# A change to a kernel

A Trainium2 kernel in raw Bass. Each change is traced through the code before it is run; then its result is given, and at the end why.

## The inputs

From the reference program:

~~~python
kernel_name = 'mk_gps_d1_gnn_r8_5b1157'
~~~

The reference program's inputs, by name, type and shape:

~~~text
x: float32 [1250, 768]
src: int32 [40000]
dst: int32 [40000]
edge_type_3: int32 [40000]
L0_gnn_W1: float32 [3, 768, 768]
L0_gnn_q1: float32 [768, 4]
L0_gnn_k1: float32 [768, 4]
L0_gnn_b1: float32 [768]
L0_gnn_W2: float32 [3, 768, 768]
L0_gnn_q2: float32 [768, 1]
L0_gnn_k2: float32 [768, 1]
L0_gnn_b2: float32 [768]
L0_mix_W_qkv: float32 [768, 2304]
L0_mix_b_qkv: float32 [2304]
L0_mix_W_out: float32 [768, 768]
L0_mix_b_out: float32 [768]
L0_ffn_weight_t: int8 [768, 768]
L0_ffn_bias: float32 [768]
~~~

## The kernel

This version passes the check below. Parts that the changes do not touch are left out, as marked.

~~~python
from contextlib import ExitStack
import concourse.bass as bass
from concourse import mybir
F32 = mybir.dt.float32
F16 = mybir.dt.float16
BF16 = mybir.dt.bfloat16
I32 = mybir.dt.int32
I8 = mybir.dt.int8
U16 = mybir.dt.uint16
ALU = mybir.AluOpType
ACT = mybir.ActivationFunctionType
AX = mybir.AxisListType
ds = bass.ds
P = 128
N = 1250
D = 768
E = 40000
R = 3
H = 4
HD = D // H
K6 = D // P
NB = -(-N // P)
NPAD = NB * P
# ... lines 24 to 31 left out
ET = 125
NT = E // ET
CW = 384
# ... lines 35 to 41 left out
NRG = 4
ROWS = ((0, 4), (4, 8), (8, NB))
RG = NPAD // NRG
# ... lines 45 to 56 left out
WT_TILES = 2 * R * K6
PW = 25
PRE = 6
PM = 3 * K6
# ... lines 61 to 66 left out
TM = 3
# ... lines 68 to 74 left out
def build(nc, x, src, dst, et, W1, q1, k1, b1, W2, q2, k2, b2, Wqkv, bqkv, Wo, bo, wf, bf, W1t, W2t, out):
    ctx = ExitStack()
    with ctx:
# ... lines 78 to 88 left out
        def place(name, shape, dt, offset):
            return nc.alloc_sbuf_tensor_at(name, shape, dt, offset=base + KEEP + -(-offset // 32) * 32)
        ident = keep("ident", [P, P], F32, 4)
        ident16 = keep("ident16", [P, P], F16, 2)
        identb = keep("identb", [P, P], BF16, 2)
        pat = keep("pat", [P, QN], U16, 2)
        iota_l = keep("iota_l", [P, P], F16, 2)
# ... lines 96 to 110 left out
        wqk_hi = keep("wqk_hi", [P, K6, 2 * R * H], F16, 2)
        wqk_lo = keep("wqk_lo", [P, K6, 2 * R * H], F16, 2)
        wqk2_hi = keep("wqk2_hi", [P, K6, 2 * R], F16, 2)
        wqk2_lo = keep("wqk2_lo", [P, K6, 2 * R], F16, 2)
        codeT = keep("codeT", [P, NTP], F32, 4)
        sloT = keep("sloT", [P, NTP], F32, 4)
        zrow = keep("zrow", [P, 8], F16, 2)
        bcol = keep("bcol", [P, K6], F32, 4)
        bres = keep("bres", [P, K6], F32, 4)
        bsplit = keep("bsplit", [P, 3, K6], BF16, 2)
        ocol = keep("ocol", [P, K6], F32, 4)
        o2col = keep("o2col", [P, K6], F32, 4)
        osplit = keep("osplit", [P, 3, K6], BF16, 2)
        bq1 = keep("bq1", [P, K6], F32, 4)
        nbq = keep("nbq", [P, K6], F32, 4)
        bone = keep("bone", [2 * 3, P], BF16, 2)
        assert used[0] <= base + KEEP, used
        xt_hi = place("xt_hi", [P, K6, NPAD], F16, 0)
        xt_lo = place("xt_lo", [P, K6, NPAD], F16, 15360)
        wst = [place(f"wst{j}", [P, K6, CW], F32, 30720 + 9216 * j) for j in range(2)]
        w_hi = [place(f"w_hi{j}", [P, K6, CW], F16, 49152 + 4608 * j) for j in range(2)]
        w_lo = [place(f"w_lo{j}", [P, K6, CW], F16, 58368 + 4608 * j) for j in range(2)]
        X = place("X", [P, NB, D], F32, 67584)
        KF = place("KF", [P, NB, D], F32, 98304)
        V = place("V", [P, NB, K6, P + 1], F32, 129024)
        QF = place("QF", [P, K6, NPAD], F32, 98304)
        nmr = place("nmr", [P, 4, 1], F32, 172800)
        xn = [place(f"xn{j}", [P, D], F32, 159984 + 3072 * j) for j in range(2)]
        ev_t = [place(f"ev_t{j}", [P, CW], F32, 166400 + 1536 * j) for j in range(2)]
        ev_m = [place(f"ev_m{j}", [P, CW], F32, 169600 + 1536 * j) for j in range(2)]
        yt_hi = place("yt_hi", [P, K6, NPAD], F16, 159984)
        yt_lo = place("yt_lo", [P, K6, NPAD], F16, 159984 + 15360)
        q_m = [place(f"q_m{j}", [P, RG], F32, 70656 + 1280 * j) for j in range(NRG)]
# ... lines 144 to 164 stand in the diff
        cb = [place(f"cb{j}", [P, QN], U16, 185344 + 1280 * j) for j in range(2)]
        cc_ = [place(f"cc{j}", [P, QN], U16, 145408 + 1280 * j) for j in range(2)]
        ev = [place(f"ev{j}", [P, CW], F32, 67584 + 1536 * j) for j in range(2)]
        ev2 = [place(f"ev2_{j}", [P, 2, CW], F16, 67584 + 1536 * j) for j in range(2)]
        hn = [place(f"hn{j}", [P, NDB, CW], F32, 72288 + 15360 * j) for j in range(2)]
        kq2 = place("kq2", [2 * R, NPAD], F32, 82944)
# ... lines 171 to 211 left out
        b1_bc = place("b1_bc", [P, D], F32, 69216)
        x2 = [place(f"x2_{r}", [P, NB, XR2], F16, (70784, 0, 30784)[r]) for r in range(R)]
# ... lines 214 to 216 left out
        ph2 = [place(f"ph2_{j}", [P, GW + 4], F16, 194112 + 512 * j) for j in range(2)]
        pl2 = [place(f"pl2_{j}", [P, GW + 4], F16, 195136 + 512 * j) for j in range(2)]
        ot = [place(f"ot{j}", [P, D], F32, (67712, 196160)[j]) for j in range(2)]
        ac = [place(f"ac{j}", [P, D], F32, 61568 + 3072 * j) for j in range(2)]
# ... lines 221 to 239 left out
        ps = ctx.enter_context(nc.psum_tensor("ps", [P, 8, 512], F32))
# ... lines 241 to 257 left out
        ob_d = scratch("ob_d", (3, D), BF16)
        def sub(t, i):
            v = t[:, ds(i, 1)]
            if len(v.shape) == 2:
                return v
            names = "abcd"[:len(v.shape) - 2]
            return v.rearrange(f"p o {' '.join(names)} -> p (o {names[0]}) {' '.join(names[1:])}")
        consts_done = sem("consts_done")
        x_in = [sem(f"x_in{p}") for p in range(NB // 2)]
        bias_in = sem("bias_in")
# ... lines 268 to 272 left out
        ln_done = sem("ln_done")
# ... lines 274 to 285 left out
        kvd_done = sem("kvd_done")
        q_done = sem("q_done")
        q_mm = sem("q_mm")
        q_ee = sem("q_ee")
        q_out = sem("q_out")
# ... lines 291 to 298 left out
        qk_ready = sem("qk_ready")
        wt_in = [sem(f"wt_in{j}") for j in range(6)]
        wt_hi_done = sem("wt_hi_done")
        wt_lo_done = sem("wt_lo_done")
# ... lines 303 to 373 left out
        ob_io = sem("ob_io")
# ... lines 375 to 388 left out
        def weights_free(eng, c):
            if c < C_Q:
                eng.wait_ge(g_done, NB * (c + 1))
            elif c < C_O:
                eng.wait_ge(q_done, 3 * NRG * (c - C_Q + 1))
# ... lines 394 to 407 left out
        W_K, W_V, W_S, W_Q = 0, NB, 3 * NB, 3 * NB + 3
        QW = 3
# ... lines 410 to 424 left out
        C_Q, C_O, C_X = 4, 6, 8
# ... lines 426 to 457 left out
        def store_h(sp, h, parts=(0, 1)):
# ... lines 459 to 487 left out
        def _(sp):
# ... lines 489 to 493 left out
            for a, arr in enumerate((src, dst, et)):
# ... lines 495 to 497 left out
            sp.dma_start(bk_bc[:, :], bqkv[D:3 * D].unsqueeze(0).to_broadcast([P, 2 * D])).then_inc(bias_in, 16)
            sp.dma_start(bq_col[:, :], bqkv[0:D].rearrange("(k p) -> p k", p=P), allow_slow_non_contiguous=True).then_inc(bias_in, 16)
# ... lines 500 to 509 left out
            sp.wait_ge(tab_io, 16)
            sp.dma_start(tabrow[:, :], tab_d[:, :]).then_inc(tab_io, 16)
            chunk_load(3)
            for i0, i1 in ((0, 1), (1, NB // 2)):
                with sp.Fori(i0, i1) as ii:
                    for u in range(2):
# ... lines 516 to 521 stand in the diff
                        for u in range(2):
                            store_window(sp, W_V + 2 * (c * (NB // 2) + ii) + u, cb, u)
                    if i0 == 0:
                        chunk_load(5 + c)
# ... lines 526 to 546 stand in the diff
            for q in range(K6):
                for u in range(QW):
                    for t in ((0, 1), (2, 3), (4,), (5,))[u] if QW == 4 else ((0, 1), (2, 3), (4, 5))[u]:
                        wq_load(6 * q + t + 6)
                    store_window(sp, W_Q + QW * q + u, cc_, (QW * q + u) % 2)
                if q == 0:
                    sp.wait_ge(ob_io, 16)
                    sp.dma_start(orow[:, :], ob_d[:, :]).then_inc(ob_io, 16)
                if q == 1:
                    chunk_load(7)
            for i in range(NB):
                for w in block_windows(i):
                    store_window(sp, w, cc_, (w - W_Q) % 2)
            sp.wait_ge(y_lo, 2 * NB)
            sp.wait_ge(wt_used, WT_TILES)
            sp.wait_ge(ct_out[0], 16 * 31 + 16)
            sp.wait_ge(ct_out[1], 16 * 29 + 16)
            load_windows(sp, 0, 2, 0)
            for n in range(4):
                load_o(sp, n)
            load_windows(sp, 2, 8, 1)
            sp.wait_ge(kr_out, len(ROWS))
# ... lines 569 to 628 left out
            sp.dma_start(b1_bc[:, :], b1.unsqueeze(0).to_broadcast([P, D])).then_inc(b1_in, 16)
# ... lines 630 to 668 left out
            for m in range(2 * R):
# ... lines 670 to 676 left out
                def block_pair(m, ii):
# ... lines 678 to 687 left out
                    if m == M2_0 + 3:
                        for u in range(2):
                            b = 2 * ii + u
                            sp.dma_start(x2[0][:, ds(b, 1), 0:2 * D], x2_d[0, ds(b, 1), :, :].rearrange("b p n -> p b n")).then_inc(x2_in[0], 16)
# ... lines 692 to 705 left out
            for r in range(1, R):
                sp.dma_start(x2[r][:, :, 0:2 * D], x2_d[r].rearrange("b p n -> p b n")).then_inc(x2_in[r], 16)
# ... lines 708 to 733 left out
        def _(pool):
# ... lines 735 to 763 left out
            def rstd_part(j, n, mean_var, out, rows=P):
                pool.wait_ge(mv_done, n + 1)
                pool.tensor_tensor(vare[0:rows, j, :], mean_var[0:rows, 1:2], cst[0:rows, 0:1], ALU.add).then_inc(vare_done, 1)
                pool.wait_ge(vare_done, n + 1)
                pool.tensor_tensor(out[0:rows, :], vare[0:rows, j, :], cst[0:rows, 1:2], ALU.pow).then_inc(rstd_done, 1)
            for n in range(NB):
                j = n % 4
                pool.wait_ge(mv_done, n + 1)
                if n >= 4:
                    pool.wait_ge(ln_done, n - 3)
# ... lines 774 to 780 left out
            pool.wait_ge(qk_ready, 64)
            pool.tensor_scalar(qkn[:, :, :, :], qkn[:, :, :, :], SPLIT, None, ALU.mult).then_inc(qk_ready, 1)
            pool.tensor_scalar(qkn2[:, :, :], qkn2[:, :, :], SPLIT, None, ALU.mult).then_inc(qk_ready, 1)
            pool.wait_ge(qk_ready, 66)
            pool.tensor_copy(qk[:, :, 0, :].rearrange("p k (t h) -> p k t h", t=2), qkn[:, :, :, :]).then_inc(qk_ready, 1)
            pool.tensor_copy(qk2[:, :, 0, :], qkn2[:, :, :]).then_inc(qk_ready, 1)
            pool.wait_ge(qk_ready, 68)
            pool.tensor_tensor(qk[:, :, 1, :].rearrange("p k (t h) -> p k t h", t=2), qkn[:, :, :, :], qk[:, :, 0, :].rearrange("p k (t h) -> p k t h", t=2), ALU.subtract).then_inc(qk_ready, 1)
            pool.tensor_tensor(qk2[:, :, 1, :], qkn2[:, :, :], qk2[:, :, 0, :], ALU.subtract).then_inc(qk_ready, 1)
            pool.wait_ge(bias_in, 80)
            pool.tensor_tensor(ocol[:, :], ocol[:, :], o2col[:, :], ALU.add).then_inc(ob_step, 1)
            pool.tensor_tensor(bq1[:, :], bq_col[:, :], ones[:, 0:K6], ALU.add)
            pool.tensor_tensor(nbq[:, :], cst[:, 4:4 + K6], bq_col[:, :], ALU.subtract).then_inc(bq_done, 1)
            pool.memset(one3[:, :], 1.0)
            pool.wait_ge(ob_step, 1)
            pool.tensor_copy(osplit[:, 0, :], ocol[:, :]).then_inc(ob_step, 1)
            pool.wait_ge(ob_step, 2)
            pool.tensor_tensor(o2col[:, :], ocol[:, :], osplit[:, 0, :], ALU.subtract).then_inc(ob_step, 1)
            pool.wait_ge(ob_step, 3)
            pool.tensor_copy(osplit[:, 1, :], o2col[:, :]).then_inc(ob_step, 1)
            pool.wait_ge(ob_step, 4)
            pool.tensor_tensor(ocol[:, :], o2col[:, :], osplit[:, 1, :], ALU.subtract).then_inc(ob_step, 1)
            pool.wait_ge(ob_step, 5)
            pool.tensor_copy(osplit[:, 2, :], ocol[:, :]).then_inc(ob_step, 1)
            pool.tensor_copy(bsplit[:, 0, :], bcol[:, :]).then_inc(bf_step, 1)
            pool.wait_ge(bf_step, 1)
            pool.tensor_tensor(bres[:, :], bcol[:, :], bsplit[:, 0, :], ALU.subtract).then_inc(bf_step, 1)
# ... lines 808 to 810 left out
            pool.tensor_tensor(bcol[:, :], bres[:, :], bsplit[:, 1, :], ALU.subtract).then_inc(bf_step, 1)
            pool.wait_ge(bf_step, 4)
            pool.tensor_copy(bsplit[:, 2, :], bcol[:, :]).then_inc(bf_step, 1)
# ... lines 814 to 835 left out
            pool.memset(xt_lo[:, :, ND:NPAD], 0.0).then_inc(pad_done, 1)
# ... lines 837 to 849 left out
            for r in range(1, R):
                pool.memset(x2[r][:, :, 2 * D:2 * D + 1], 1.0).then_inc(one_done, 1)
# ... lines 852 to 864 left out
        def _(act):
            def w_hi_part(c):
# ... lines 867 to 869 left out
                act.activation(w_hi[c % 2][:, :, :], wst[c % 2][:, :, :], ACT.Copy).then_inc(w_hi_done, 1)
            for p in range(NB // 2):
                for j in range(2):
                    n = 2 * p + j
                    act.wait_ge(nmr_done, 2 * n + 2)
                    act.activation(xn[j][:, :], X[:, n, :], ACT.Identity, bias=nmr[:, n % 4, :], scale=rstd[:, n % 4, :]).then_inc(ln_done, 1)
                for j in range(2):
                    for hf in range(2):
                        i = 2 * p + j
                        act.wait_ge(tr_done, 2 * i + hf + 1)
                        act.activation(xt_hi[:, 3 * hf:3 * hf + 3, i * P:(i + 1) * P],
# ... lines 881 to 890 left out
            for c in range(2):
                with act.Fori(0, NB // 2) as ii:
                    for j in range(2):
# ... lines 894 to 896 left out
                        act.activation(ev_m[j][:, :], ev_t[j][:, :], ACT.Relu, scale=-1.0).then_inc(kv_m, 1)
                        act.wait_ge(kv_m, n + 1)
                        act.activation(ev_m[j][:, :], ev_m[j][:, :], ACT.Exp, scale=-1.0).then_inc(kv_e, 1)
# ... lines 900 to 902 left out
            for c in range(2):
                with act.Fori(0, NB // 2) as ii:
# ... lines 905 to 910 left out
            def late_out(w):
                k = w - W_Q
                window_out(w, 6, cc_, k % 2, k // 2 + 3 * NB // 2 + (1 if k % 2 else 2))
            def wt_high(t):
                act.wait_ge(wt_in[t % 6], 16 * (t // 6 + 1))
# ... lines 916 to 938 stand in the diff
                for hf in range(2):
                    act.wait_ge(y_tr, 2 * i + hf + 1)
                    act.activation(yt_hi[:, 3 * hf:3 * hf + 3, i * P:(i + 1) * P], ps[:, 2 + hf, 0:3 * P].rearrange("p (k n) -> p k n", k=3),
                                   ACT.Copy).then_inc(y_hi, 1)
                for w in block_windows(i):
                    late_out(w)
                if i == 2:
                    act.wait_ge(wt_used, WT_TILES)
                    act.activation(wqk_s[:, :, :], ps[:, 4, 0:K6 * 4 * R * H].rearrange("p (k s n) -> p k s n", k=K6, s=2)[:, :, 1, :], ACT.Copy, scale=SPLIT ** -2).then_inc(wqk_step, 1)
                    act.activation(wqk2_s[:, :, :], ps[:, 5, 0:K6 * 4 * R].rearrange("p (k s n) -> p k s n", k=K6, s=2)[:, :, 1, :], ACT.Copy, scale=SPLIT ** -2).then_inc(wqk_step, 1)
# ... lines 949 to 952 left out
            for g, (b0, b1) in enumerate(ROWS):
# ... lines 954 to 956 left out
            act.activation(kcol_leak[:, :, :], kcol[:, :, R * H:2 * R * H], ACT.Copy, scale=0.2).then_inc(kl_done, 1)
# ... lines 958 to 975 left out
            def mask(w):
# ... lines 977 to 983 left out
                act.activation(mt[w % 2][:, :, :].rearrange("p a (u k) -> p u a k", u=2),
                               CT[:, 2 * w:2 * w + 2, :, :, :].rearrange("p u a r d -> p u a (r d)"),
                               ACT.Relu, bias=cst[:, 3:4], scale=BIG).then_inc(mt_done, 1)
# ... lines 987 to 1005 left out
            for n in range(S1 // PM, NE):
# ... lines 1007 to 1011 left out
                if 0 <= j < 2:
                    act.activation(tb[j][:, :], qbc[0][:, 1, :], ACT.Exp, bias=kcol_leak[:, j, 0:1]).then_inc(y_exp, 1)
                elif 2 <= j < 4:
                    act.activation(vb_f[j - 2][:, :], qbc[0][:, 0, :], ACT.Exp, bias=kcol[:, j - 2, R * H:R * H + 1]).then_inc(x_done, 1)
            def head_tail(h, step):
                b0, b1 = PARTS[step // 3]
                if step % 3 == 0:
                    act.wait_ge(hm_step, 2 * h + step // 3 + 1)
                    if h >= 1:
                        act.wait_ge(hf_done, 2 * h)
                    act.activation(he_e[0:DB, b0:b1, :], he_m[0:DB, b0:b1, :], ACT.Relu, scale=-1.0).then_inc(hx_step, 1)
                elif step % 3 == 1:
                    act.wait_ge(hx_step, 6 * h + step)
                    act.activation(he_e[0:DB, b0:b1, :], he_e[0:DB, b0:b1, :], ACT.Exp, scale=-1.0).then_inc(hx_step, 1)
                else:
                    act.activation(he[0:DB, b0:b1, 0:HD], he_m[0:DB, b0:b1, :], ACT.Relu).then_inc(hx_step, 1)
# ... lines 1028 to 1035 left out
            def pair(i, ss, sums_of=None):
                a, n = i % R * H + i // R, i * NB + 2 * ss
                for j in range(2):
                    act.wait_ge(v_step, n + j + 1)
                    act.activation(tb[j][:, :], qbc[i % 2][:, 1, :], ACT.Exp, bias=sub(kcol_leak, 2 * ss + j)[:, a:a + 1]).then_inc(y_exp, 1)
                if sums_of is not None:
                    head_sums(sums_of)
                for j in range(2):
                    act.wait_ge(p_done, n + j + 1)
                    act.activation(vb[j][:, :], qbc[i % 2][:, 0, :], ACT.Exp, bias=sub(kcol, 2 * ss + j)[:, R * H + a:R * H + a + 1]).then_inc(x_done, 1)
# ... lines 1046 to 1079 left out
            act.activation(kcol_leak[:, :, 0:R], kcol[:, :, R:2 * R], ACT.Copy, scale=0.2).then_inc(kl_done, 1)
# ... lines 1081 to 1087 left out
            def exp_v(g, r, ss):
                n = U2 + (g * R + r) * NB + 2 * ss
                for j in range(2):
                    act.wait_ge(v_step, V2_0 + 2 * (n - U2 + j) + 2)
                    act.activation(v2[j][:, :], v2[j][:, :], ACT.Exp).then_inc(x_done, 1)
# ... lines 1093 to 1098 left out
            for m in range(2 * R):
                c = C_2 + m + 1
                if 1 <= m < 2 * R - 1:
                    with act.Fori(0, 3) as ii:
# ... lines 1103 to 1105 left out
                        act.activation(w_hi[c % 2][:, ds(2 * ii, 2), :], wst[c % 2][:, ds(2 * ii, 2), :], ACT.Copy).then_inc(w_hi_done, 1)
# ... lines 1107 to 1126 left out
            for g in range(NG):
                for r in range(R):
# ... lines 1129 to 1131 left out
                    else:
                        for ss in range(NB // 2):
                            exponentials2(g, r, ss)
                            if 1 <= ss <= 3:
                                act.wait_ge(wf_in, 16)
                                k2 = slice(2 * ss - 2, 2 * ss)
# ... lines 1138 to 1149 left out
        def _(dve):
# ... lines 1151 to 1155 left out
            def tables(k):
                if k == 0:
# ... lines 1158 to 1162 left out
                    dve.scalar_tensor_tensor(e_key[0:rest, 2, :], e_flt[0:rest, 2, 1, :], 3.0, e_flt[0:rest, 2, 2, :], ALU.mult, ALU.add).then_inc(e_step, 1)
# ... lines 1164 to 1211 left out
                elif k == 4:
# ... lines 1213 to 1217 left out
                    dve.tensor_scalar(tab[:, 6:7], tab[:, 5:6], TF + 1.0, TM // 2 - float(TF), ALU.max, ALU.add).then_inc(e_base, 1)
                    dve.wait_ge(e_base, 3)
                    dve.tensor_scalar(tab[:, 7:8], tab[:, 6:7], 1.0 / TM, MAGIC, ALU.mult, ALU.add).then_inc(e_base, 1)
# ... lines 1221 to 1234 left out
            def lo_half(i, j, hf):
                dve.wait_ge(th_done, 2 * i + hf + 1)
                dve.tensor_tensor(xt_lo[:, 3 * hf:3 * hf + 3, ds(i * P, P)],
                                  ps[:, 4 * (i // 2 % 2) + 2 * j + hf, 0:3 * P].rearrange("p (k n) -> p k n", k=3),
                                  xt_hi[:, 3 * hf:3 * hf + 3, ds(i * P, P)], ALU.subtract).then_inc(tl_done, 1)
# ... lines 1240 to 1256 left out
            def one_hots(w, tile0, count, first):
# ... lines 1258 to 1264 left out
                with dve.Fori(0, count) as jj:
                    n1 = dve.snap(first + jj + 1)
                    t0 = dve.snap(nc.s_assert_within(tf + TM * jj + TF, TF, NTP - TM, skip_runtime_bounds_check_because="tile0 + TF + TM * count <= NTP for every window of the table"))
                    more, more_slots = codeT[0:ET, ds(t0, TM)], sloT[0:ET, ds(t0, TM)]
# ... lines 1269 to 1272 left out
            def w_lo_part(c):
# ... lines 1274 to 1277 left out
                dve.tensor_tensor(w_lo[c % 2][:, :, :], wst[c % 2][:, :, :], w_hi[c % 2][:, :, :], ALU.subtract).then_inc(w_lo_done, 1)
            def count_part(w):
                one_hots(w, *window(dve, w))
            def k_sum(c, n, j):
                dve.wait_ge(g_done, n + 1)
                dve.wait_ge(kv_out, n + 1)
                dve.tensor_tensor(ev_t[j][:, :], ps[:, 6 + j, 0:CW], bk_bc[:, c * CW:(c + 1) * CW], ALU.add).then_inc(g_free, 1)
            def k_part(c, n, j, k_block):
                dve.wait_ge(kv_e, n + 1)
                dve.scalar_tensor_tensor(k_block[:, c * CW:(c + 1) * CW], ev_t[j][:, :], 0.0, ev_m[j][:, :], ALU.max, ALU.add).then_inc(kv_out, 1)
# ... lines 1288 to 1291 left out
            dve.wait_ge(bias_in, 32)
            for p in range(NB // 2):
# ... lines 1294 to 1301 left out
                if p == 3:
                    dve.wait_ge(tab_io, 32)
                    dve.wait_ge(pat_done, 1)
                    count_part(0)
            for i0, i1 in ((0, 1), (1, NB // 2)):
                with dve.Fori(i0, i1) as ii:
                    for j in range(2):
                        of_w = window(dve, W_K + 2 * ii + j + 1)
                        k_sum(1, NB + 2 * ii + j, j)
                        one_hots(W_K + 2 * ii + j + 1, *of_w)
                    for j in range(2):
                        k_part(1, NB + 2 * ii + j, j, sub(KF, 2 * ii + j))
                if i0 == 0:
                    w_lo_part(2)
            for c in range(2):
                for i0, i1 in ((0, 1), (1, NB // 2)):
                    with dve.Fori(i0, i1) as ii:
                        for j in range(2):
                            i = 2 * ii + j
                            n = (2 + c) * NB + i
                            of_w = window(dve, W_V + 2 * (c * (NB // 2) + ii) + j + 1)
                            dve.wait_ge(g_done, n + 1)
                            dve.tensor_tensor(sub(V, i)[:, 3 * c:3 * c + 3, 0:P], ps[:, 6 + j, 0:CW].rearrange("p (k n) -> p k n", k=3),
                                              bk_bc[:, D + c * CW:D + (c + 1) * CW].rearrange("p (k n) -> p k n", k=3), ALU.add).then_inc(g_free, 1)
                            one_hots(W_V + 2 * (c * (NB // 2) + ii) + j + 1, *of_w)
                    if i0 == 0:
                        w_lo_part(3 + c)
            count_part(W_S + 1)
            count_part(W_S + 2)
            dve.wait_ge(kvs_done, 2)
            dve.memset(kvd[:, :, :], 0.0).then_inc(kvd_done, 1)
            dve.wait_ge(kvd_done, 1)
            for p6 in range(K6):
                o = p6 % 3 * (P + 1)
                for hf in range(2):
                    h0, h1 = 64 * hf, 64 * hf + 64
                    dve.tensor_copy(kvd[h0:h1, p6, h0:h1], ps[h0:h1, 4 + p6 // 3, o + h0:o + h1])
                    last = dve.tensor_copy(kvd[h0:h1, p6, P + hf:P + hf + 1], ps[h0:h1, 4 + p6 // 3, o + P:o + P + 1])
            last.then_inc(kvd_done, 1)
# ... lines 1341 to 1366 stand in the diff
                    last = dve.tensor_scalar(rdn[i % 2][:, K6 * b:K6 * b + K6].rearrange("p (k u) -> p k u", u=2),
                                             ps[:, b, 0:3 * AW].rearrange("p (k n) -> p k n", k=3)[:, :, P:AW], 1e-6, None, ALU.max)
                last.then_inc(y_den, 1)
                dve.wait_ge(y_den, 2 * i + 1)
                dve.reciprocal(rdn[i % 2][:, :], rdn[i % 2][:, :]).then_inc(y_den, 1)
# ... lines 1372 to 1381 left out
            for i in range(NB):
# ... lines 1383 to 1388 left out
                for w in block_windows(i):
                    if w + 1 < NWN:
                        count_part(w + 1)
                if i == 2:
                    dve.wait_ge(wqk_step, 2)
                    dve.scalar_tensor_tensor(wqk_f[:, :, :], ps[:, 4, 0:K6 * 4 * R * H].rearrange("p (k s n) -> p k s n", k=K6, s=2)[:, :, 0, :], SPLIT ** -2,
                                             wqk_s[:, :, :], ALU.mult, ALU.add).then_inc(wqk_step, 1)
                    dve.scalar_tensor_tensor(wqk2_f[:, :, :], ps[:, 5, 0:K6 * 4 * R].rearrange("p (k s n) -> p k s n", k=K6, s=2)[:, :, 0, :], SPLIT ** -2,
                                             wqk2_s[:, :, :], ALU.mult, ALU.add).then_inc(wqk_step, 1)
# ... lines 1398 to 1405 left out
            def o_out(n):
                dve.wait_ge(oa_in[n % 4], 16 * (n // 4 + 1))
                dve.wait_ge(g_done, 4 * NB + n + 1)
                dve.tensor_tensor(oa[n % 4][:, :], ps[:, 6 + n % 2, 0:CW], oa[n % 4][:, :], ALU.add).then_inc(g_free, 1)
# ... lines 1410 to 1413 left out
            for w in range(NW):
# ... lines 1415 to 1417 left out
                for k, h in enumerate(range(H - 1, -1, -1)):
# ... lines 1419 to 1430 left out
            def softmax_tables(t0, nh, tr_count, q_sem, q_count, mr, qr, al, al2, mx, mx2, tq):
# ... lines 1432 to 1436 left out
                for r in range(R):
                    dve.tensor_tensor(al[0:NW, r, :, :].rearrange("p h (u d) -> p h u d", u=2),
                                      mr[0:NW, :, :].rearrange("p h (u r d) -> p h u r d", u=2, r=R)[:, :, :, r, :],
                                      qv[:, r, :, :].rearrange("p h (u d) -> p h u d", u=2), ALU.add).then_inc(t_step, 1)
# ... lines 1441 to 1524 left out
            def ht_lo(hf, k0, k1):
                for k in range(k0, k1):
                    b, n = BLOCKS[k], hf * NDB + k
                    dve.wait_ge(th_done, 2 * NB + n + 1)
                    dve.tensor_tensor(xt_lo[:, 3 * hf:3 * hf + 3, b * DB:(b + 1) * DB],
                                      ps[:, n % 4, 0:3 * DB].rearrange("p (k n) -> p k n", k=3),
                                      xt_hi[:, 3 * hf:3 * hf + 3, b * DB:(b + 1) * DB], ALU.subtract).then_inc(tl_done, 1)
# ... lines 1532 to 1595 left out
            def group_out(g):
                dve.wait_ge(mm_done, H * R * NB + (g + 1) * R * NB + 2)
                for b in range(2):
# ... lines 1599 to 1608 left out
                    for hf in range(2):
                        dve.scalar_tensor_tensor(y[0:DB, hf * CW:(hf + 1) * CW], ps[0:DB, bank + hf, 0:CW], oz[b][0:DB, 1:2],
                                                 ac[b][0:DB, hf * CW:(hf + 1) * CW], ALU.mult, ALU.add).then_inc(o_step, 1)
# ... lines 1612 to 1614 left out
            def quantise(b):
# ... lines 1616 to 1621 left out
                dve.tensor_scalar(fn[j][0:DB, :], fn[j][0:DB, :], 50.0, MAGIC, ALU.mult, ALU.add).then_inc(f_step, 1)
# ... lines 1623 to 1648 left out
            def block_out(b):
                dve.wait_ge(f_mm, b + 1)
                for hf in range(2):
                    cols = slice(hf * CW, (hf + 1) * CW)
                    dve.scalar_tensor_tensor(fx[0:DB, b, cols], ps[0:DB, 4 + 2 * (b % 2) + hf, 0:CW], 0.02 * 0.01, fx[0:DB, b, cols],
                                             ALU.mult, ALU.add).then_inc(f_out, 1)
# ... lines 1655 to 1659 left out
        def _(pe):
# ... lines 1661 to 1675 left out
            for p in range(NB // 2):
                for j in range(2):
                    i = 2 * p + j
                    pe.wait_ge(ln_done, i + 1)
# ... lines 1680 to 1694 left out
            def count_window(w, bank, count, first):
                pe.wait_ge(ct_ev, w + 1)
                def tile(u, start):
                    for q in range(2):
                        last = pe.matmul(ps[:, bank + q, 0:QH], oh_p[0:ET, u, :], oh_q[0:ET, u, q * QH:(q + 1) * QH],
                                         start=start, stop=False, skip_group_check=True)
                    return last
                for i in range(2):
                    pe.wait_ge(oh_rdy[i], w + 1)
                    for u in range(2 * i, 2 * i + 2):
                        last = tile(u, u == 0)
                    last.then_inc(oh_free[i], 1)
                with pe.Fori(0, count) as jj:
                    n1 = pe.snap(first + jj + 1)
                    pe.wait_ge(oh_rdy[2], n1)
                    for u in range(TF, TG):
                        last = tile(u, False)
                    last.then_inc(oh_free[2], 1)
                pe.matmul(ps[:, bank + 1, 0:2], ident16[:, :], zrow[:, 0:2], start=False, stop=True, skip_group_check=True).then_inc(ct_cnt, 1)
            pe.wait_ge(w_lo_done, 1)
            for i in range(NB):
                pe.wait_ge(g_free, i + 1)
                product(0, xt_hi, xt_lo, i, 6 + i % 2).then_inc(g_done, 1)
# ... lines 1718 to 1722 left out
            for c in range(1, 4):
                pe.wait_ge(w_lo_done, c + 1)
                with pe.Fori(0, NB // 2) as ii:
                    for j in range(2):
# ... lines 1727 to 1730 left out
                        product(c, xt_hi, xt_lo, 2 * ii + j, 6 + j).then_inc(g_done, 1)
                        count_window(w, 2 * j, count, first)
# ... lines 1733 to 1735 left out
            for p6 in range(K6):
# ... lines 1737 to 1743 left out
                if p6 % 2:
                    count_window(W_S + p6 // 2, 6, *window(pe, W_S + p6 // 2)[1:])
            def wq_tile(t):
                r, nb = t // K6 % R, t % K6
                hi, lo = wt_hi[t % 3], wt_lo[t % 3]
                pe.wait_ge(wt_lo_done, t + 1)
                for k in range(K6):
                    if t < WT_TILES // 2:
                        o = ps[:, 4, k * 4 * R * H:(k + 1) * 4 * R * H].rearrange("p (t x) -> p t x", t=4)[:, :, r * H:(r + 1) * H]
                        q = qk[:, nb, :, :]
                    else:
                        o = ps[:, 5, k * 4 * R:(k + 1) * 4 * R].rearrange("p (t x) -> p t x", t=4)[:, :, r]
                        q = qk2[:, nb, :, :]
                    cols = slice(k * P, (k + 1) * P)
                    pe.matmul(o, hi[:, cols], q.rearrange("p s x -> p (s x)"), start=(t % (WT_TILES // 2) == 0 and k == 0), stop=False, skip_group_check=True)
                    last = pe.matmul(o[:, 0:2], lo[:, cols], q[:, 0, :], start=False, stop=(nb == K6 - 1), skip_group_check=True)
                last.then_inc(wt_used, 1)
            pe.wait_ge(ct_ev, W_S + 1)
            for c in range(2):
                cc = C_Q + c
                pe.wait_ge(w_lo_done, cc + 1)
# ... lines 1765 to 1790 stand in the diff
                for i in range(i0, i1):
                    o = ps[:, 4, i * n:(i + 1) * n]
                    for k in range(K6):
                        a_hi, a_lo = xt_hi[:, k, i * P:(i + 1) * P], xt_lo[:, k, i * P:(i + 1) * P]
                        pe.matmul(o, a_hi, hi[:, k, :], start=(i == 0 and k == 0), stop=False, skip_group_check=True)
                        pe.matmul(o, a_hi, lo[:, k, :], start=False, stop=False, skip_group_check=True)
# ... lines 1797 to 1799 left out
            def weighted(i):
                if i >= 1:
                    pe.wait_ge(y_n, i)
                for p6 in range(K6):
                    last = pe.matmul(ps[:, p6 // 3, p6 % 3 * AW:(p6 % 3 + 1) * AW], QF[:, p6, i * P:(i + 1) * P], kvd[:, p6, :],
# ... lines 1805 to 1807 left out
            for i in range(NB):
# ... lines 1809 to 1817 left out
                for w in block_windows(i):
                    count_window(w, 6, *window(pe, w)[1:])
                if i < 2:
                    wq_tile(WT_TILES - 2 + i)
# ... lines 1822 to 1825 left out
            def node_rows(n, layer):
                pe.wait_ge(kc_free, layer)
                for g, (b0, b1) in enumerate(ROWS):
# ... lines 1829 to 1846 left out
            def product_steps(q0, q1):
                for q in range(q0, q1):
                    n, k, step = q // PM, q % PM // 3, q % 3
# ... lines 1850 to 1864 left out
            pe.wait_ge(ob_io, 32)
# ... lines 1866 to 1930 left out
            for m in range(2 * R):
                cc = C_2 + m
                pe.wait_ge(w_lo_done, parts_to(cc))
                with pe.Fori(0, NB // 2) as ii:
                    for j in range(2):
                        pe.wait_ge(g_free, 12 * NB + m * NB + 2 * ii + j + 1)
                        product(cc, xt_hi, xt_lo, 2 * ii + j, 6 + j).then_inc(g_done, 1)
# ... lines 1938 to 1943 left out
            def unit_products2(g, r, s, j, first):
                rows = x2[r]
                def cols(a, b):
# ... lines 1947 to 2037 left out
~~~

## The check

Each version is built for the chip and then run in the instruction-level simulator with its race detector on. The run must end, and the outputs must be finite and agree with the reference within bounds. A version can fail by a data race, a semaphore race, a deadlock, NaN or inf, wrong values, a read of memory that it has not written, or a refusal by the build. The simulator fills memory that was never written with NaN and refuses most reads of bytes that still belong to an earlier tile.

## Change 1, to the kernel above

~~~diff
--- before.py
+++ after.py
@@ -144,21 +144,21 @@
         kvd = place("kvd", [P, K6, AW], F32, 134144)
         yn = [place(f"yn{j}", [P, D], F32, (129024, 137280)[j]) for j in range(2)]
         rdn = [place(f"rdn{j}", [P, 2 * K6], F32, 140352 + 64 * j) for j in range(2)]
-        wt = [place(f"wt{j}", [P, D], F32, (148480 if j < 3 else 76864) + 3072 * j) for j in range(6)]
+        wt = [place(f"wt{j}", [P, D], F32, (67584, 86080, 89152, 92224, 148480, 151552)[j]) for j in range(6)]
         wt_hi = [place(f"wt_hi{j}", [P, D], F16, 75776 + 1536 * j) for j in range(3)]
         wt_lo = [place(f"wt_lo{j}", [P, D], F16, 80384 + 1536 * j) for j in range(3)]
-        qk = place("qk", [P, K6, 2, 2 * H], F16, 158016)
-        qk2 = place("qk2", [P, K6, 2, 2], F16, 158272)
+        qk = place("qk", [P, K6, 2, 2 * H], F16, 95552)
+        qk2 = place("qk2", [P, K6, 2, 2], F16, 95744)
         wqk_s = place("wqk_s", [P, K6, 2 * R * H], F32, 132096)
         wqk2_s = place("wqk2_s", [P, K6, 2 * R], F32, 132672)
         wqk_f = place("wqk_f", [P, K6, 2 * R * H], F32, 132832)
         wqk2_f = place("wqk2_f", [P, K6, 2 * R], F32, 133408)
-        qkn = place("qkn", [P, K6, 2, H], F32, 157696)
-        qkn2 = place("qkn2", [P, K6, 2], F32, 157888)
+        qkn = place("qkn", [P, K6, 2, H], F32, 95296)
+        qkn2 = place("qkn2", [P, K6, 2], F32, 95488)
         sel = place("sel", [2 * R * H, H, 2, R, WN], F32, 195840)
         kq = place("kq", [2 * R * H, NPAD], F32, 190720)
         bk_bc = place("bk_bc", [P, 2 * D], F32, 176128)
-        orow = place("orow", [3, D], BF16, 69120)
+        orow = place("orow", [3, D], BF16, 95776)
         one3 = place("one3", [3, P], BF16, 85824)
         oh_q = place("oh_q", [P, TG, QN], F16, 190720)
         oh_p = place("oh_p", [P, TG, P], F16, 200800)
@@ -516,6 +516,23 @@
                         store_window(sp, W_K + 2 * ii + u, cb, u)
                 if i0 == 0:
                     chunk_load(4)
+            def wq_load(t):
+                if t >= WT_TILES:
+                    return
+                if t >= 6:
+                    sp.wait_ge(wt_lo_done, t - 5)
+                w = (W1t, W2t)[t // (WT_TILES // 2)]
+                sp.dma_start(wt[t % 6][:, :], w[t // K6 % R, t % K6 * P:(t % K6 + 1) * P, :]).then_inc(wt_in[t % 6], 16)
+            sp.wait_ge(ln_done, NB)
+            sp.dma_start(qkn[:, :, 0, :], q1.rearrange("(k p) h -> p k h", p=P), allow_slow_non_contiguous=True).then_inc(qk_ready, 16)
+            sp.dma_start(qkn[:, :, 1, :], k1.rearrange("(k p) h -> p k h", p=P), allow_slow_non_contiguous=True).then_inc(qk_ready, 16)
+            sp.dma_start(qkn2[:, :, 0:1], q2.rearrange("(k p) h -> p k h", p=P), allow_slow_non_contiguous=True).then_inc(qk_ready, 16)
+            sp.dma_start(qkn2[:, :, 1:2], k2.rearrange("(k p) h -> p k h", p=P), allow_slow_non_contiguous=True).then_inc(qk_ready, 16)
+            sp.dma_start(ocol[:, :], bo.rearrange("(p c) -> p c", c=K6)).then_inc(bias_in, 16)
+            sp.dma_start(o2col[:, :], b2.rearrange("(p c) -> p c", c=K6)).then_inc(bias_in, 16)
+            sp.dma_start(bcol[:, :], bf.rearrange("(p c) -> p c", c=K6)).then_inc(bias_in, 16)
+            for t in range(4):
+                wq_load(t)
             for c in range(2):
                 for i0, i1 in ((0, 1), (1, NB // 2)):
                     with sp.Fori(i0, i1) as ii:
@@ -526,21 +543,7 @@
             for k in range(3):
                 store_window(sp, W_S + k, cb, k % 2)
             sp.wait_ge(kvs_done, 2)
-            sp.dma_start(qkn[:, :, 0, :], q1.rearrange("(k p) h -> p k h", p=P), allow_slow_non_contiguous=True).then_inc(qk_ready, 16)
-            sp.dma_start(qkn[:, :, 1, :], k1.rearrange("(k p) h -> p k h", p=P), allow_slow_non_contiguous=True).then_inc(qk_ready, 16)
-            sp.dma_start(qkn2[:, :, 0:1], q2.rearrange("(k p) h -> p k h", p=P), allow_slow_non_contiguous=True).then_inc(qk_ready, 16)
-            sp.dma_start(qkn2[:, :, 1:2], k2.rearrange("(k p) h -> p k h", p=P), allow_slow_non_contiguous=True).then_inc(qk_ready, 16)
-            sp.dma_start(ocol[:, :], bo.rearrange("(p c) -> p c", c=K6)).then_inc(bias_in, 16)
-            sp.dma_start(o2col[:, :], b2.rearrange("(p c) -> p c", c=K6)).then_inc(bias_in, 16)
-            sp.dma_start(bcol[:, :], bf.rearrange("(p c) -> p c", c=K6)).then_inc(bias_in, 16)
-            def wq_load(t):
-                if t >= WT_TILES:
-                    return
-                if t >= 6:
-                    sp.wait_ge(wt_lo_done, t - 5)
-                w = (W1t, W2t)[t // (WT_TILES // 2)]
-                sp.dma_start(wt[t % 6][:, :], w[t // K6 % R, t % K6 * P:(t % K6 + 1) * P, :]).then_inc(wt_in[t % 6], 16)
-            for t in range(6):
+            for t in range(4, 6):
                 wq_load(t)
             sp.wait_ge(ob_step, 6)
             sp.dma_start(ob_d.rearrange("j (p c) -> p j c", c=K6), osplit[:, :, :]).then_inc(ob_io, 16)
@@ -916,23 +919,33 @@
                 if t >= 3:
                     act.wait_ge(wt_used, t - 2)
                 act.activation(wt_hi[t % 3][:, :], wt[t % 6][:, :], ACT.Copy, scale=SPLIT).then_inc(wt_hi_done, 1)
+            def exponential(q, g):
+                n = q * NRG + g
+                act.wait_ge(q_done, n + 1)
+                if n >= NRG:
+                    act.wait_ge(q_out, n - NRG + 1)
+                act.activation(q_m[g][:, :], ps[:, g, 0:RG], ACT.Relu, bias=nbq[:, q:q + 1], scale=-1.0).then_inc(q_mm, 1)
+                act.wait_ge(q_mm, n + 1)
+                act.activation(q_m[g][:, :], q_m[g][:, :], ACT.Exp, scale=-1.0).then_inc(q_ee, 1)
             act.wait_ge(bq_done, 1)
+            wt_high(0)
             for c in range(2):
                 for fb in range(3):
                     q = 3 * c + fb
                     wa = W_Q + QW * q
-                    for k in range(K6):
-                        if k in (2, 4, 5)[:QW - 1]:
-                            late_out(wa + (2, 4, 5).index(k))
-                        wt_high(6 * q + k)
-                    for g in range(NRG):
-                        n = q * NRG + g
-                        act.wait_ge(q_done, n + 1)
-                        if n >= NRG:
-                            act.wait_ge(q_out, n - NRG + 1)
-                        act.activation(q_m[g][:, :], ps[:, g, 0:RG], ACT.Relu, bias=nbq[:, q:q + 1], scale=-1.0).then_inc(q_mm, 1)
-                        act.wait_ge(q_mm, n + 1)
-                        act.activation(q_m[g][:, :], q_m[g][:, :], ACT.Exp, scale=-1.0).then_inc(q_ee, 1)
+                    wt_high(6 * q + 1)
+                    late_out(wa)
+                    wt_high(6 * q + 2)
+                    wt_high(6 * q + 3)
+                    exponential(q, 0)
+                    exponential(q, 1)
+                    wt_high(6 * q + 4)
+                    late_out(wa + 1)
+                    wt_high(6 * q + 5)
+                    exponential(q, 2)
+                    if q + 1 < K6:
+                        wt_high(6 * q + 6)
+                    exponential(q, 3)
                     late_out(wa + QW - 1)
                 w_hi_part(C_O + c)
             for i in range(NB):
@@ -1341,26 +1354,37 @@
             def wt_low(t, k):
                 dve.wait_ge(wt_hi_done, t + 1)
                 dve.scalar_tensor_tensor(wt_lo[k % 3][:, :], wt[k][:, :], SPLIT, wt_hi[k % 3][:, :], ALU.mult, ALU.subtract).then_inc(wt_lo_done, 1)
-            def query_block(q):
+            def query_out(q, g):
+                n = q * NRG + g
+                dve.wait_ge(q_ee, n + 1)
+                dve.scalar_tensor_tensor(sub(QF, q)[:, g * RG:(g + 1) * RG], ps[:, g, 0:RG], sub(bq1, q), q_m[g][:, :],
+                                         ALU.add, ALU.max).then_inc(q_out, 1)
+            def query_block(q, more=True):
                 wa = W_Q + QW * q
-                for k in range(K6):
-                    wt_low(6 * q + k, k)
-                    if k in (1, 3, 4)[:QW - 1]:
-                        count_part(wa + (1, 3, 4).index(k) + 1)
-                for g in range(NRG):
-                    n = q * NRG + g
-                    dve.wait_ge(q_ee, n + 1)
-                    dve.scalar_tensor_tensor(sub(QF, q)[:, g * RG:(g + 1) * RG], ps[:, g, 0:RG], sub(bq1, q), q_m[g][:, :],
-                                             ALU.add, ALU.max).then_inc(q_out, 1)
+                wt_low(6 * q + 1, 1)
+                count_part(wa + 1)
+                wt_low(6 * q + 2, 2)
+                wt_low(6 * q + 3, 3)
+                query_out(q, 0)
+                query_out(q, 1)
+                count_part(wa + 2)
+                wt_low(6 * q + 4, 4)
+                wt_low(6 * q + 5, 5)
+                query_out(q, 2)
+                if more:
+                    wt_low(6 * q + 6, 0)
+                query_out(q, 3)
                 count_part(wa + QW)
+            wt_low(0, 0)
             count_part(W_Q)
             dve.wait_ge(ct_out[0], 16 * (3 * NB // 2 + 2) + 16)
             dve.wait_ge(ct_out[1], 16 * (3 * NB // 2 + 1) + 16)
             dve.wait_ge(bq_done, 1)
             query_block(0)
             w_lo_part(5)
-            with dve.Fori(1, K6) as q:
+            with dve.Fori(1, K6 - 1) as q:
                 query_block(q)
+            query_block(K6 - 1, False)
             def normalised(i):
                 dve.wait_ge(y_done, i + 1)
                 for b in range(2):
@@ -1765,26 +1789,27 @@
                 for fb in range(3):
                     wa = W_Q + QW * (3 * c + fb)
                     of_w = [window(pe, wa + u)[1:] for u in range(QW)]
-                    for k in range(K6):
-                        if k in (2, 4, 5)[:QW - 1]:
-                            u = (2, 4, 5).index(k)
-                            count_window(wa + u, 6, *of_w[u])
-                        t = 6 * (3 * c + fb) + k - 2
-                        if t == 0:
-                            pe.wait_ge(kvd_done, 2)
-                            pe.wait_ge(qk_ready, 70)
-                        if t >= 0:
-                            wq_tile(t)
-                        w_h, w_l = w_hi[cc % 2][:, k, fb * P:(fb + 1) * P], w_lo[cc % 2][:, k, fb * P:(fb + 1) * P]
-                        for step, (w, t) in enumerate(((w_h, xt_hi), (w_h, xt_lo), (w_l, xt_hi))):
-                            for g in range(NRG):
-                                n = (3 * c + fb) * NRG + g
-                                if k == 0 and step == 0 and n >= NRG:
-                                    pe.wait_ge(q_out, n - NRG + 1)
-                                last = pe.matmul(ps[:, g, 0:RG], w, t[:, k, g * RG:(g + 1) * RG], start=(k == 0 and step == 0),
-                                                 stop=(k == K6 - 1 and step == 2))
-                                if k == K6 - 1 and step == 2:
-                                    last.then_inc(q_done, 1)
+                    for g in range(NRG):
+                        n = (3 * c + fb) * NRG + g
+                        for k in range(K6):
+                            m = 6 * g + k
+                            if m % 4 == 0:
+                                if m in (8, 16):
+                                    count_window(wa + m // 8 - 1, 6, *of_w[m // 8 - 1])
+                                t = 6 * (3 * c + fb) + m // 4 - 2
+                                if t == 0:
+                                    pe.wait_ge(kvd_done, 2)
+                                    pe.wait_ge(qk_ready, 70)
+                                if t >= 0:
+                                    wq_tile(t)
+                            if k == 0 and n >= NRG:
+                                pe.wait_ge(q_out, n - NRG + 1)
+                            w_h, w_l = w_hi[cc % 2][:, k, fb * P:(fb + 1) * P], w_lo[cc % 2][:, k, fb * P:(fb + 1) * P]
+                            cols = slice(g * RG, (g + 1) * RG)
+                            pe.matmul(ps[:, g, 0:RG], w_h, xt_hi[:, k, cols], start=(k == 0), stop=False)
+                            pe.matmul(ps[:, g, 0:RG], w_h, xt_lo[:, k, cols], start=False, stop=False)
+                            last = pe.matmul(ps[:, g, 0:RG], w_l, xt_hi[:, k, cols], start=False, stop=(k == K6 - 1))
+                        last.then_inc(q_done, 1)
                     count_window(wa + QW - 1, 6, *of_w[QW - 1])
             pe.wait_ge(q_out, 2 * 3 * NRG)
             def node_columns(hi, lo, n, i0, i1):
~~~

### Trace

1. Hunks in order.
   - Placement: `wt[0..5]` move to 67584, 86080, 89152, 92224, 148480, 151552. `qk`, `qk2`, `qkn`, `qkn2` move to 95552, 95744, 95296, 95488. `orow` moves to 95776.
   - SP: the `qkn`/`qkn2`/`ocol`/`o2col`/`bcol` loads and `wq_load(0..3)` move before the V windows, behind `ln_done >= NB`. `wq_load(4..5)` stay behind `kvs_done`.
   - ACT: the order of `wt_high`, `late_out` and the exponentials (`q_m`, banks 0 to 3) changes.
   - DVE: `query_block` is reordered, `wt_low` runs one tile ahead, and the last block is peeled.
   - PE: the query product becomes group-outer, with `wq_tile` and windows at m = 0, 4, ..., 20.

2. Sizes in the old X region (67584 to 98304), bytes per partition.
   - `wt0` takes 67584..70656. `q_m` is 4 x 1280, at 70656..75776. `wt_hi` takes 75776..80384 and `wt_lo` 80384..84992.
   - `one3` is 256 bytes, at 85824..86080. `wt1..3` take 86080..95296.
   - `qkn` is 6\*2\*4\*4 = 192, at 95296..95488. `qkn2` is 48, at 95488..95536.
   - `qk` is 6\*2\*8\*2 = 192, at 95552..95744.
   - `qk2` is 6\*2\*2\*2 = 48, at 95744..95792.
   - `orow` is 1536, at 95776..97312.
   All these offsets are multiples of 32, so `place` does not move them. `orow` starts 16 bytes before `qk2` ends. The shared bytes are elements 16..23 of `qk2`, that is k = 4 and k = 5, on partitions 0 to 2.

3. Are both buffers live together? `qk2` is written by Pool (`tensor_copy(qk2[:, :, 0, :]...)`, then the subtract into `qk2[:, :, 1, :]`) before `ob_step` advances. `orow` is written by SP in the query loop at q == 0, after `sp.wait_ge(ob_io, 16)`. PE reads `qk2[:, nb, :, :]` in `wq_tile(t)` for t >= 18. Tiles with nb = 4 or 5 are t = 22, 23, 28, 29, 34, 35. The first of them is issued at q = 4 on PE (6\*4 + 0 - 2 = 22). So the write of `orow` falls between the writing and the reading of the last 16 bytes of `qk2`.

4. Does anything order that DMA with the PE reads? Its completion adds 16 to `ob_io`, making 32. The printed wait for 32 is `pe.wait_ge(ob_io, 32)`, far below the query loop and the y loop where the last tiles run. `wq_tile(22)` waits for `wt_lo_done >= 23`. That chains to `wt_hi_done`, to `wt_in[4]`, and to a different DMA, which SP issued later on the same queue. The Trainium skill, in "DMA: Bandwidth & Descriptors", says two DMAs on the same queue or engine are not ordered in completion and that the completion semaphore is the ordering an author has. The `wt_in` count is not `orow`'s own completion semaphore, so write and read may be unordered. If the write has landed, as is likely, tiles 22, 23 and the rest multiply by bf16 halves of the output bias in place of `q2`/`k2` coefficients.

5. Is the overlap harmless because `lhsT` or `q` skips partitions 0 to 2? The matmul takes `q = qk2[:, nb, :, :]` over all 128 partitions, and nothing masks 0 to 2. Conversely, no printed line rewrites `qk2` after the `orow` load, so PE would consume the foreign bytes.

6. Moved loads: is X dead? ACT reads X in the `ln_done` activations, and `sp.wait_ge(ln_done, NB)` waits for all ten. The DVE statistics precede each through `mv_done`. Other occupants of 67584..98304 at that time are in left-out lines. `wt4` and `wt5` lie inside V (129024..159984) and are still loaded only after `kvs_done >= 2`.

7. `bias_in`: could the early `ocol`, `o2col`, `bcol` increments help meet `dve.wait_ge(bias_in, 32)`? SP issues them only behind its K-window stores, whose one-hots DVE makes after that wait, so SP cannot issue them before it is passed. Pool waits for the full 80.

8. Deadlock check, q = 0.
   - ACT: tiles 0, 1, `late_out(wa)`, tile 2, then tile 3, which needs `wt_used >= 1`.
   - PE: group 0, two k of group 1, then at m = 8 window wa (one-hots from `count_part(W_Q)`) and tile 0 (lo 1). So tile 3 proceeds.
   - DVE: lo 1, `count_part(wa + 1)`, lo 2, lo 3, outputs 0 and 1. Group 1 ends at m = 11, so `q_done` 2 arrives.
   - PE at m = 12 runs tile 1. At m = 16 it runs window wa+1, its one-hots already made, and tile 2. At m = 20 it runs tile 3 (lo 4).
   - ACT tile 5 needs `wt_used` 3, from m = 16. Tile 6 needs 4, from m = 20, and `wt_in[0]` at 32, whose load waits for `wt_lo_done` 1.
   - SP loads 8 and 9 need lo 3 and 4; 10 and 11 need 5 and 6. All precede what depends on them.

9. Middle and last trips. At q = 1, PE m = 0 runs tile 4 (lo 5, done in q = 0), and `k == 0` waits for `q_out` 1. SP load 12 needs lo 7, made by `wt_low(6 * q + 6, 0)` in q = 0. At q = 5, ACT skips tile 36, as does `query_block(K6 - 1, False)`. Tile 35 needs `wt_used` 33, which is tile 32 at m = 16. PE ends at tile 33, and the y loop supplies 34 and 35. The wait counts balance.

10. PSUM: PE starts bank g again only after `q_out` n - 3, after both ACT and DVE have read it. In the same block, ACT and DVE on bank g are chained by `q_ee`. Bank 4 is protected at tile 0 by `kvd_done >= 2`. The group-outer order gives the same 18 matmuls per group with one start, so accumulation is intact.

11. Weighing: schedules and semaphores close, but the new placement does not. The DMA into `orow` writes 95776..95792 while PE still has reads of `qk2` there to come. The race detector should report this pair on any schedule, if nothing orders them. The secondary effect would be wrong layer-2 query/key columns, seen only if the detector treated the queue as ordered. The forecast is a data race between the `orow` load and the `qk2` operand of `wq_tile(22)`.

Verdict before the run: it fails with a data race (chance of passing: 4 in 100).

### Result

The version read memory that it had not written, or went out of bounds.

~~~text
RuntimeError: Attempt to read data for sbuf tensor qk2_128 (id: 85) accessed memory that's potentially conflicting with
  - orow_138 (line 90, 
~~~

## Trying a fix

Steps 2 to 4 found this: the message, cut after "orow_138 (line 90, ", has a read of `qk2_128` meeting `orow_138`, placed at 95776 inside 95744..95792. The repair needs disjoint bytes; moving only `orow` leaves the new schedule intact.

~~~diff
--- before.py
+++ after.py
@@ -159,5 +159,5 @@
         kq = place("kq", [2 * R * H, NPAD], F32, 190720)
         bk_bc = place("bk_bc", [P, 2 * D], F32, 176128)
-        orow = place("orow", [3, D], BF16, 95776)
+        orow = place("orow", [3, D], BF16, 95808)
         one3 = place("one3", [3, P], BF16, 85824)
         oh_q = place("oh_q", [P, TG, QN], F16, 190720)
~~~

At 95808, a multiple of 32, `orow` begins 16 bytes after `qk2` ends and stops at 97344, 960 bytes below `QF` at 98304. The other printed query-phase buffers are disjoint, and the traced counts close. The remaining risk is an occupant of this old X range in a left-out line, or a missed ordering that the first error hid. A pass is likely. Chance of passing: 87 in 100.

The patched version failed with a data race.

~~~text
RaceCondition: Single-core race (core 0)
WRITE(oa2_156) without proper synchronization with prior op READ(orow_138) which is PE instruction #2937, but this WRITE is only synchronized with PE instructions through #2881. The current op is SDMA packets on HWDGE queue of SP (qSPDynamicHW) engines 0,1,2,3,4,5,6,7,8,9,10,11,12,13,14,15 (#132 on engine 0).
Prior Instruction I-16125 :  PE Matmult wait:S[g_free]>=42 out=[dt.float32@ps_set+3584:[[4096, 128], [1, 384]]] in=[dt.bfloat16@orow_138_set:[[768, 3], [1, 384]], dt.bfloat16@one3_139_set:[[128, 3], [1, 128]]] start_tensor_calc=True stop_tensor_calc=False tile_size=(32, 128) tile_position=(0, 0) 
[cut]
~~~

### A second try, on top of the first

The first fault is gone and one it hid shows; the first patch fell short, because 95808 is shared with `oa2`. The message, cut at the end, has an SP DMA write `oa2_156` while PE instruction #2937, a matmul waiting for `g_free` 42, still reads `orow_138`; the write is ordered only behind #2881. SP issues `load_o(0..3)` after `wt_used`, without waiting for those bias matmuls. The change moved `orow` into these bytes. A repair needs bytes free through the output product. The original 69120 held `orow` throughout, but `wt0` now covers 67584..70656. Its last tile is 30, so the `orow` load must also wait for `wt_lo_done` 31. A slot inside the old V likely meets the windows loaded before the product.

~~~diff
--- before.py
+++ after.py
@@ -159,5 +159,5 @@
         kq = place("kq", [2 * R * H, NPAD], F32, 190720)
         bk_bc = place("bk_bc", [P, 2 * D], F32, 176128)
-        orow = place("orow", [3, D], BF16, 95808)
+        orow = place("orow", [3, D], BF16, 69120)
         one3 = place("one3", [3, P], BF16, 85824)
         oh_q = place("oh_q", [P, TG, QN], F16, 190720)
@@ -553,5 +553,6 @@
                         wq_load(6 * q + t + 6)
                     store_window(sp, W_Q + QW * q + u, cc_, (QW * q + u) % 2)
-                if q == 0:
+                if q == K6 - 1:
+                    sp.wait_ge(wt_lo_done, WT_TILES - 5)
                     sp.wait_ge(ob_io, 16)
                     sp.dma_start(orow[:, :], ob_d[:, :]).then_inc(ob_io, 16)
~~~

`WT_TILES - 5` is 31. DVE makes low part 30 at the end of block q = 4, after ACT read `wt0`, so both readers and the tile's DMA precede the `orow` write. SP reaches this after block q = 5's stores, and PE waits for `ob_io` 32 only before the output product, so no cycle forms. Later users of 69120 keep their original ordering. Left-out users of the other moved slots remain the risk, a smaller one. Chance of passing: 87 in 100.

The patched version passed the check.

The pass confirms that `orow` at 69120 meets neither `qk2` nor `oa2`, and that waiting for `wt_lo_done` 31 closes no cycle. It cures both faults; the patched version was not run on a chip. It gives up the early `orow` load, now at q = 5. The first try guessed that left-out lines kept 95808..97344 free. The place of `oa2` is in a left-out line too, so only the race message shows that it shares bytes with that range. The remark on a slot in V is an untested guess too.

## Why change 1 failed

The rule comes from the check's text: most reads of bytes that another tensor has taken are refused. Before the change `qk2` lay at 158272 and `orow` at 69120, so no write of one could reach the other. The message does not print the reader; tile 22 is the likely one.

The second fault has its own rule. A DMA into bytes that an engine still reads needs a wait that follows those reads, and `orow` is read until the last bias matmul of the output product. At 69120, before the change, the `orow` bytes did not meet the `oa2` load. With `wt0` now over it, the slot is free only once tile 30 has been used, so the placement and the later load are needed together.

A chip would be harmed by the first fault too: the DMA writes bias pieces over live `qk2` entries, and no printed line rewrites them (not run).

The trace in hindsight. Steps 2 to 5 reached the first cause. Step 11 went wrong in turning it into a forecast of the failure kind. It said "The race detector should report this pair on any schedule", assuming that nothing orders the pair. The check's text also lists a refused read of bytes that belong to another tile. The `orow` load is issued at q == 0, while PE's first read of the shared bytes comes in its q = 4 block. The write has most likely landed by then, and the read meets foreign bytes.

Step 11 also said wrong columns would be seen "only if the detector treated the queue as ordered". That is false: the refused read ends the run before any value is compared.

The trace compared the new place of `orow` with the query-phase buffers and did not follow its life to the output product. The clash with `oa2` therefore showed only in the first try's run. The range that the change chose, 95776 to 97312, differs from the tried one by 32 bytes at each end, so it most likely had that clash too. The patched version has neither pair.

To carry over. When a change packs hand-placed buffers, add each size in bytes to its offset and compare with the next offset, for every phase up to the buffer's last read. If the overlapping write is ordered before a later read of the old tensor, and nothing rewrites the old tensor's bytes in between, expect most such reads to be refused as another tensor's bytes.
